# A change to a kernel

A Trainium2 kernel in raw Bass. Each change is traced through the code before it is run; then its result is given, and at the end why.

## The inputs

From the reference program:

~~~python
kernel_name = 'mk_prb_d4_jaxref_r8_629be7'
~~~

The reference program's inputs, by name, type and shape:

~~~text
L0_attn_x: float32 [4, 256, 512]
L0_attn_wq: float32 [512, 512]
L0_attn_wk: float32 [512, 512]
L0_attn_wv: float32 [512, 512]
L0_attn_wo: float32 [512, 512]
L0_ffn_gate_qweight: int32 [64, 1376]
L0_ffn_gate_scales: float32 [4, 1376]
L0_ffn_gate_qzeros: int32 [4, 172]
L0_ffn_gate_g_idx: int32 [512]
L0_ffn_up_qweight: int32 [64, 1376]
L0_ffn_up_scales: float32 [4, 1376]
L0_ffn_up_qzeros: int32 [4, 172]
L0_ffn_up_g_idx: int32 [512]
L0_ffn_down_qweight: int32 [172, 512]
L0_ffn_down_scales: float32 [10, 512]
L0_ffn_down_qzeros: int32 [10, 64]
L0_ffn_down_g_idx: int32 [1376]
L1_attn_w_qkv: float32 [768, 512]
L1_attn_b_qkv: float32 [768]
L1_attn_w_o: float32 [512, 512]
L1_attn_b_o: float32 [512]
L1_ffn_W_gate: float32 [1376, 512]
L1_ffn_W_up: float32 [1376, 512]
L1_ffn_W_down: float32 [512, 1376]
L2_attn_Wq: float32 [512, 4096]
L2_attn_bq: float32 [4096]
L2_attn_Wk: float32 [512, 4096]
L2_attn_bk: float32 [4096]
L2_attn_Wv: float32 [512, 4096]
L2_attn_bv: float32 [4096]
L2_attn_Wo: float32 [4096, 512]
L2_attn_bo: float32 [512]
L2_attn_gq: float32 [4096]
L2_attn_gk: float32 [4096]
L2_ffn_w1: float32 [1376, 512]
L2_ffn_w3: float32 [1376, 512]
L2_ffn_w2: float32 [512, 1376]
L2_ffn_lora_A1: float32 [16, 512]
L2_ffn_lora_B1: float32 [1376, 16]
L2_ffn_lora_A3: float32 [16, 512]
L2_ffn_lora_B3: float32 [1376, 16]
L2_ffn_lora_A2: float32 [16, 1376]
L2_ffn_lora_B2: float32 [512, 16]
L3_attn_wq_w: float32 [512, 512]
L3_attn_wq_b: float32 [512]
L3_attn_wk_w: float32 [16, 512]
L3_attn_wk_b: float32 [16]
L3_attn_wv_w: float32 [16, 512]
L3_attn_wv_b: float32 [16]
L3_attn_wo_w: float32 [512, 512]
L3_attn_wo_b: float32 [512]
L3_ffn_w1: float32 [1792, 512]
L3_ffn_w1_scale: float32 [14, 4]
L3_ffn_w3: float32 [1792, 512]
L3_ffn_w3_scale: float32 [14, 4]
L3_ffn_w2: float32 [512, 1792]
L3_ffn_w2_scale: float32 [4, 14]
~~~

## The kernel

This version passes the check below. Parts that the changes do not touch are left out, as marked.

~~~python
from contextlib import ExitStack
import numpy as np
import concourse.bass as bass
from concourse import mybir
P = 128
BATCH, SEQ, D = 4, 256, 512
TOK = BATCH * SEQ
HALF = 512
NH = TOK // HALF
KT = D // P
SLOTS = 4
HEADS, HD = 32, 16
HPC = P // HD
QC = HEADS // HPC
RING = 11
KV1 = 8
PACK = 8
# ... lines 18 to 26 left out
RANK = 16
# ... lines 28 to 43 left out
C_PAIR = 1546
C_LORA = 1548
C_GROUP, C_GROUPS, C_LAST, C_ZERO, C_PART2, C_PART3 = range(1552, 1558)
C_NEG = 1560
C_WIDTH = 1568
LORA_PARTS = ((1, 1, 2, 2, 3, 1), (1, 2, 1, 2, 1, 3))
LORA_ROWS = RANK * 6
def constants():
# ... lines 52 to 59 left out
    half = ang[:, np.arange(P) % (HD // 2)].T
# ... lines 61 to 65 left out
    for side, kinds in enumerate(LORA_PARTS):
        kind = np.repeat(np.array(kinds), RANK)
# ... lines 68 to 70 left out
    for _, row, groups in TABLES:
        for part in range(4):
# ... lines 73 to 80 left out
        self.sem, self.by = sem, by
        self.count = 1
    def reserve(self, n):
        base = self.count
        self.count += n
        return base
# ... lines 87 to 89 left out
def build(nc, t, out):
    ctx = ExitStack()
    with ctx:
        def sb(name, shape, dt=F32):
            return ctx.enter_context(nc.sbuf_tensor(name, shape, dt))
        signals = []
        def sig(name, by):
            signals.append(Signal(ctx.enter_context(nc.semaphore(name)), by))
            return signals[-1]
# ... lines 99 to 102 left out
        cst = sb("cst", [P, C_WIDTH])
# ... lines 104 to 116 left out
        xT = sb("xT", [P, KT, TOK])
        xn_hi = sb("xn_hi", [P, KT, TOK], F32R)
        with ExitStack() as own:
            _, st_top, st_inv, st_o = [own.enter_context(nc.sbuf_tensor(n, s, F32)) for n, s in (
                ("st_pad0", [P, TOK]), ("st_top", [P, 2, 2, P]), ("st_inv", [P, SEQ]), ("st_o", [P, 2, SEQ]))]
        xn_lo = sb("xn_lo", [P, KT, TOK], F32R)
        nat = sb("nat", [P, SLOTS, D])
        with ExitStack() as own:
            p_front = own.enter_context(nc.sbuf_tensor("p_front", [P, 2 * SLOTS, 512], F32))
        w_hi = sb("w_hi", [P, SLOTS, D], F32R)
        w_lo = sb("w_lo", [P, SLOTS, D], F32R)
        arena_at = nc.sbuf_base
        def arena(*tensors):
            with ExitStack() as own:
                made = [own.enter_context(nc.sbuf_tensor(n, s, *(dt or [F32]))) for n, s, *dt in tensors]
            assert nc.sbuf_base == arena_at
            return made
        F11, F14 = -(-F0 // P), F3 // P
        x_nat, = arena(("x_nat", [P, TOK // P, D]))
        cen, sq, inv = arena(("cen", [P, KT, TOK]), ("sq", [P, KT, TOK]), ("inv", [P, TOK]))
        HOT = dict(gate=0, up=D, down=2 * D)
        h0_hi, h0_lo, sgf0, hot16, table, deq, hot_f, scale_f, zero_i = arena(
            ("h0_hi", [P, F11, TOK], F32R), ("h0_lo", [P, F11, TOK], F32R), ("sgf0", [P, 2, NH, HALF]),
            ("hot16", [P, 2 * D + F11 * P], BF16), ("table", [P, 2, F0], BF16), ("deq", [P, 2, D]),
            ("hot_f", [P, F0]), ("scale_f", [P, F0]), ("zero_i", [P, PACK, F0 // PACK], I32))
        _, _, wrapped, packed = arena(("h0", [P, F11, TOK]), ("h0_too", [P, F11, TOK]), ("wrapped", [P, F0]),
                                      ("packed", [P, F0 // PACK], I32))
        h1_hi, h1_lo, sgf1 = arena(
            ("h1_hi", [P, F11, TOK], F32R), ("h1_lo", [P, F11, TOK], F32R), ("sgf1", [P, 2, NH, HALF]))
        LORA_W = F11 * P
        PAD2 = (229344 - arena_at - 4 * (2 * F11 * TOK + 4 * HALF) - 2 * F0 - 4 * LORA_W - 4 * D - 2 * D - 8 * LORA_W) // 32 * 8
        h2_hi, h2_lo, sgf2, a2st, _, bst, ast, b2st, lora_f1, lora_f0 = arena(
            ("h2_hi", [P, F11, TOK], F32R), ("h2_lo", [P, F11, TOK], F32R), ("sgf2", [P, 2, NH, HALF]),
# ... lines 150 to 152 left out
        lora_f = (lora_f0, lora_f1)
        h3_hi, h3_lo, sgf3 = arena(
            ("h3_hi", [P, F14, TOK], F32R), ("h3_lo", [P, F14, TOK], F32R), ("sgf3", [P, 2, NH, HALF]))
        ST = 2 * HD
        STACK = 3
        ROWS = STACK * ST
        PAIRS = HPC // 2
# ... lines 160 to 172 stand in the diff
            ("st_p", [P, RING - 2 * SLOTS, 512]))
        _, st_lo, _, st_k, km_hi, km_lo, st_v = arena(
            ("st_hi2", [P, QC, TOK], F32R), ("st_lo", [P, QC, TOK], F32R), ("st_slot0", [P, QC, PAIRS, SEQ]),
            ("st_k", [P, 1, TOK]), ("km_hi", [P, 2, HALF], F32R), ("km_lo", [P, 2, HALF], F32R), ("st_v", [P, 1, TOK]))
        km = (km_hi, km_lo), (xn_hi[:, 0, :].rearrange("p (i t) -> p i t", i=2), xn_lo[:, 0, :].rearrange("p (i t) -> p i t", i=2))
        heads0, heads1 = Stage(), Stage()
        for x, n_v, made in ((heads0, QC, (at_rows, at_p, at_top, at_inv, at_o, xn_hi, xn_lo)),
# ... lines 180 to 182 left out
            x.val = x.rows[:, :].rearrange("p (t c j w) -> p t c j w", t=TOK // P, c=n_v, j=PAIRS)
        heads0.tiles = [(kind, c, at_x[:, (QC * n + c) % SLOTS, :]) for n, kind in enumerate("kqv") for c in range(QC)]
        heads1.tiles = [("k", 0, st_k[:, 0, :])] + [("q", c, st_q[:, c, :]) for c in range(QC)] + [("v", 0, st_v[:, 0, :])]
        heads1.split_k = [(km[half][0][:, i, :], km[half][1][:, i, :], st_k[:, 0, half * HALF:(half + 1) * HALF], i, half)
                          for half in range(NH) for i in range(2)]
        rms, ssq, raw2, sq2, rms_rows = arena(
            ("rms", [P, 2, TOK]), ("ssq", [P, 2, TOK]), ("raw2", [P, SLOTS, TOK]), ("sq2", [P, SLOTS, TOK]),
            ("rms_rows", [P, 2, TOK // P]))
        (rms_, qk_raw, qk_hi, qk_lo, val2, p2, pt2, bv2, o2_hi, o2_lo, wo_nat, wo_hi, wo_lo, small2) = arena(
            ("rms_", [P, 2, TOK]), ("qk_raw", [P, 2, 2, HALF]),
            ("qk_hi", [P, 2, 2, HALF], F32R), ("qk_lo", [P, 2, 2, HALF], F32R),
            ("val2", [P, NH, HALF // P, GRP2 * HD2]), ("p2", [P, 4, 2, SEQ]), ("pt2", [P, 2, 2, SEQ]),
            ("bv2", [P, GRP2]), ("o2_hi", [P, NH, GRP2, HALF], F32R), ("o2_lo", [P, NH, GRP2, HALF], F32R),
            ("wo_nat", [P, KT, GRP2 * P]), ("wo_hi", [P, KT, GRP2 * P], F32R), ("wo_lo", [P, KT, GRP2 * P], F32R),
            ("small2", [P, 4, 8]))
        banks = ctx.enter_context(nc.psum_tensor("banks", [P, 8, 512], F32))
        bank = [banks[:, i, :] for i in range(8)]
# ... lines 200 to 206 stand in the diff
        cst_in = sig("cst_in", "sp")
        tables_in = sig("tables_in", "sp")
        scales_in = sig("scales_in", "sp")
        hot_done = sig("hot_done", "dve")
        zero_done = sig("zero_done", "dve")
        table_clear = sig("table_clear", "pool")
        scale_done = sig("scale_done", "pool")
# ... lines 214 to 218 left out
        loaded = [sig(f"loaded{j}", "sp") for j in range(SLOTS)]
# ... lines 220 to 242 left out
        pt_ready = sig("pt_ready", "pe")
        pt_copied = sig("pt_copied", "dve")
        pv_done = sig("pv_done", "pe")
        o_normed = sig("o_normed", "dve")
        ot_ready = sig("ot_ready", "pe")
        ot_hi = sig("ot_hi", "act")
        ot_lo = sig("ot_lo", "dve")
# ... lines 250 to 257 stand in the diff
        top_copied = sig("top_copied", "act")
        shifted = sig("shifted", "pe")
        q_split = [sig("q_split_dve", "dve"), sig("q_split_pool", "pool")]
        stack_in = [[sig(f"stack{slot}_{pair}_in", "sp") for pair in range(HPC // 2)] for slot in range(2)]
        norm_done = sig("norm_done", "dve")
        xn_done = [sig("xn0_done", "dve"), sig("xn1_done", "pool")]
        v_ready = sig("v_ready", "pe")
# ... lines 265 to 292 left out
        def barrier(eng, stage):
            eng.drain().then_inc(phase, 1)
            eng.wait_ge(phase, 4 * (STAGES.index(stage) + 1))
        def join(sp, stage):
            sp.wait_ge(phase, 4 * (STAGES.index(stage) + 1))
# ... lines 298 to 301 left out
        def at(half):
            return slice(half * HALF, (half + 1) * HALF)
# ... lines 304 to 321 left out
        def sp_slot(sp, s, i):
            if isinstance(i, int) and i < SLOTS or s.mode == "direct":
                sp.wait_ge(lo.sem, s.lo0 + before(i, SLOTS))
            elif s.mode == "dequant":
                sp.wait_ge(centred.sem, s.cen0 + before(i, SLOTS))
            else:
                sp.wait_ge(turned.sem, s.turned0 + before(i, SLOTS))
        def pool_scale(pool, s, i, j, w, factors):
            pool.wait_ge(loaded[j].sem, loaded_count(s, i, j))
            v = nat[:, j, 0:w].rearrange("p (k c) -> p k c", c=P)
            nc.gpsimd.tensor_tensor(v, v, tail_bcast(factors, P), ALU.mult).then_inc(scaled.sem, 1)
        def pe_turn(pe, s, i, j, views, adapter=None):
# ... lines 334 to 338 left out
            for k, v in enumerate(views):
                rows, width = v.shape[0], v.free_size()
                to = turn_bank[j % 2][0:width, k * P:k * P + rows]
# ... lines 342 to 353 left out
        def dve_dequant(dve, s, i, j, parts):
            dve.wait_ge(loaded[j].sem, loaded_count(s, i, j))
            for n, (r, c) in enumerate(parts):
                v = nat[r, j, c].bitcast(I32)
                ins = nc.vector.tensor_scalar(v, v, shift[r, 0:1], 15, ALU.logical_shift_right, ALU.bitwise_and)
            ins.then_inc(unpacked.sem, 1)
# ... lines 360 to 362 left out
            def tiles(ap):
                return ap.rearrange("p (k c) -> p k c", c=P)
            for r, c in parts:
                ins = nc.vector.tensor_tensor(tiles(deq[r, j % 2, c]), tiles(nat[r, j, c].bitcast(I32)),
                                              spread[j % 2][r, c.start // P:c.stop // P, 0, :], ALU.subtract)
            ins.then_inc(centred.sem, 1)
            dve.wait_ge(centred.sem, s.cen0 + i + 1)
            for r, c in parts:
                ins = nc.vector.tensor_tensor(tiles(deq[r, j % 2, c]), tiles(deq[r, j % 2, c]),
                                              spread[j % 2][r, c.start // P:c.stop // P, 1, :], ALU.mult)
            ins.then_inc(dequant.sem, 1)
# ... lines 374 to 379 left out
        def act_hi(act, s, i, j, parts):
            if s.mode == "direct":
                act.wait_ge(loaded[j].sem, loaded_count(s, i, j))
                act.wait_ge(used.sem, s.used0 + before(i, SLOTS))
# ... lines 384 to 388 left out
            for r, c in parts:
                ins = nc.scalar.activation(w_hi[r, j, c], src[r, c], ACT.Copy)
            ins.then_inc(hi.sem, 1)
        def dve_lo(dve, s, i, j, parts):
            dve.wait_ge(hi.sem, s.hi0 + i + 1)
            src = chunk_source(s, j)
            for r, c in parts:
                ins = nc.vector.tensor_tensor(w_lo[r, j, c], src[r, c], w_hi[r, j, c].bitcast(F32), ALU.subtract)
            ins.then_inc(lo.sem, 1)
        def pe_chunk(pe, s, i, j, rows, rhs, to, first=True, last=True, norm=None):
# ... lines 399 to 463 left out
        def pe_start(pe, s):
            pe.wait_ge(cst_in.sem, cst_in.count)
            pe.wait_ge(x_in.sem, x_in.count)
            for half in range(NH):
                for k in range(KT):
                    n = KT * half + k
                    if n >= 2:
                        pe.wait_ge(out_read.sem, s.out0 + n - 1)
# ... lines 472 to 488 left out
        def act_start(act, s):
# ... lines 490 to 494 left out
            for half in range(NH):
                for k in range(KT):
                    n = KT * half + k
                    act.wait_ge(step_a.sem, s.a0 + n + 1)
                    nc.scalar.activation(xT[:, k, at(half)], turn_bank[n % 2][:, :], ACT.Copy).then_inc(out_read.sem, 1)
# ... lines 500 to 503 left out
        def pe_end(pe, s):
            for n in range(TOK // P):
                if n >= 2:
                    pe.wait_ge(out_read.sem, s.out0 + n - 1)
# ... lines 508 to 515 left out
        def sp_end(sp, s):
            for n in range(TOK // P):
                sp.wait_ge(out_read.sem, s.out0 + n + 1)
                sp.dma_start(out_rows[:, n, :], x_nat[:, n, :]).then_inc(io.sem, 16)
            sp.wait_ge(io.sem, io.count + 16 * (TOK // P))
# ... lines 521 to 542 left out
        def dve_norm(dve, s, before=None, opening=None):
# ... lines 544 to 549 left out
            for half in range(NH):
                dve.wait_ge(step_c.sem, s.c0 + NH * KT + half + 1)
                nc.vector.reciprocal(inv[:, at(half)], inv[:, at(half)]).then_inc(step_d.sem, 1)
# ... lines 553 to 566 left out
        def act_norm(act, s, opening=None):
            for n, (half, k) in enumerate(TILES):
                act.wait_ge(step_b.sem, s.b0 + n + 1)
                nc.scalar.activation(sq[:, k, at(half)], cen[:, k, at(half)], ACT.Square).then_inc(step_c.sem, 1)
# ... lines 571 to 576 left out
            for half, k in TILES:
                act.wait_ge(step_d.sem, s.d0 + (KT + 1) * half + k + 2)
                nc.scalar.activation(xn_hi[:, k, at(half)], cen[:, k, at(half)], ACT.Copy).then_inc(step_e.sem, 1)
        def pool_norm(pool, s):
            low_norm(pool, s, 1)
        def plan_up(width, mode, dmas, gate, up, h, sgf, spread=None, adapters=False, scales=None):
# ... lines 583 to 613 left out
        def sp_up(sp, s, opening=False):
# ... lines 615 to 708 left out
        def sp_proj(sp, s, opening=False, adapters=None):
# ... lines 710 to 728 left out
        def pe_proj(pe, s, opening=False):
# ... lines 730 to 736 left out
            def work(i, j, c):
                if c["first"] and c["tile"] >= 2:
                    pe.wait_ge(out_read.sem, s.out0 + 2 * (c["tile"] - 1))
# ... lines 740 to 751 left out
        def act_proj(act, s, opening=False):
            def work(i, j, c):
# ... lines 754 to 757 left out
                for half in range(NH):
# ... lines 759 to 761 left out
                    nc.scalar.activation(dst, acc[c["tile"] % 2][half][0:n, :], ACT.Identity,
                                         bias=0.0 if b is None else b, scale=factor).then_inc(out_read.sem, 1)
# ... lines 764 to 769 left out
        def dve_proj(dve, s, opening=False):
# ... lines 771 to 774 left out
            def work(i, j, c):
# ... lines 776 to 781 left out
                for half in range(NH):
# ... lines 783 to 785 left out
                    if c.get("bias") is None:
                        ins = nc.vector.tensor_tensor(x, a, x, ALU.add)
                    else:
                        ins = nc.vector.scalar_tensor_tensor(x, a, c["bias"], x, ALU.add, ALU.add)
                    ins.then_inc(out_read.sem, 1)
# ... lines 791 to 801 left out
        def nat_views(n, rows=P, last=P):
            return lambda j: [nat[0:rows, j, k * P:k * P + (P if k < n - 1 else last)] for k in range(n)]
        def slot(*index):
# ... lines 805 to 849 left out
        def table_column(n, rows=TABLE_ROWS):
            return cst[0:rows, n:n + 1]
        def dve_zeros(dve):
            r = slice(0, TABLE_ROWS)
            for x in range(PACK):
                ins = nc.vector.tensor_scalar(zero_i[r, x, :], packed[r, :], 32 // PACK * x, 15,
                                              ALU.logical_shift_right, ALU.bitwise_and)
            ins.then_inc(zero_done.sem, 1)
# ... lines 858 to 868 left out
        def dve_hots(dve):
# ... lines 870 to 872 left out
            nc.vector.tensor_scalar(n, h, 0.0, table_column(C_GROUPS), ALU.is_lt, ALU.mult).then_inc(hot_done.sem, 1)
            dve.wait_ge(hot_done.sem, 4)
            nc.vector.tensor_tensor(h, h, n, ALU.add).then_inc(hot_done.sem, 1)
# ... lines 876 to 878 left out
            for name, row, groups in TABLES:
                rows, n_in = slice(row, row + 4 * groups), F0 if name == "down" else D
                nc.vector.tensor_scalar(hot16[rows, HOT[name]:HOT[name] + n_in], hot_f[rows, 0:n_in],
                                        cst[rows, C_GROUP:C_GROUP + 1], None, ALU.is_equal).then_inc(hot_done.sem, 1)
        HOT_DONE, ZERO_DONE, SCALE_DONE = 9, 3, 8
        def pool_scales(pool):
            r = slice(0, TABLE_ROWS)
            v, to = scale_f[r, :], table[r, 1, :]
# ... lines 887 to 889 left out
            nc.gpsimd.tensor_copy(to, v).then_inc(scale_done.sem, 1)
            n = 2
            for mask in (C_PART2, C_PART3):
                pool.wait_ge(scale_done.sem, n)
                nc.gpsimd.tensor_scalar(to, to, table_column(mask), None, ALU.mult).then_inc(scale_done.sem, 1)
                pool.wait_ge(scale_done.sem, n + 1)
                nc.gpsimd.tensor_tensor(v, v, to, ALU.add).then_inc(scale_done.sem, 1)
                pool.wait_ge(scale_done.sem, n + 2)
                nc.gpsimd.tensor_copy(to, v).then_inc(scale_done.sem, 1)
# ... lines 899 to 917 left out
        def pe_heads(pe, proj, i):
            s = proj.heads
            kind, c, x = s.m.tiles[i]
            if kind != "v":
                return
            for half in range(NH):
                n = NH * c + half
                pe.wait_ge(out_read.sem, proj.out0 + NH * i + half + 1)
# ... lines 926 to 931 left out
        def act_heads(act, proj, i):
            s = proj.heads
            if s.split.early[i]:
                if s.rope:
                    act.wait_ge(step_d.sem, s.d0 + NH * (i + 1))
                else:
                    act.wait_ge(out_read.sem, proj.out0 + NH * (i + 1))
                act_split(act, s.split, s.split.early[i])
        def act_tile_free(act, proj, i):
            f = proj.heads.split
            if f.m is heads0 and i >= SLOTS:
                for x in range(2):
                    act.wait_ge(q_split[x].sem, f.q0[x] + i - SLOTS + 1)
        def seqs(ap):
            return ap.rearrange("p (b s) -> p b s", s=SEQ)
        def dve_heads(dve, proj, i):
            s = proj.heads
            kind, c, x = s.m.tiles[i]
            if kind != "v" and s.rope:
                dve_rope(dve, proj, i)
            for half in range(NH) if kind == "v" else ():
                n = NH * c + half
                dve.wait_ge(v_ready.sem, s.vr0 + n + 1)
                if i == s.first_v and half == 0:
                    dve.wait_ge(rows_clear.sem, s.clear + 1)
                rows = bank[6 + n % 2][:, :].rearrange("p (t j e d) -> p t j e d", t=4, j=PAIRS, e=2)
                for e in range(2):
                    ins = nc.vector.tensor_copy(s.m.val[:, 4 * half:4 * half + 4, c, :, 2 * HD * e:2 * HD * e + HD], rows[:, :, :, e, :])
                ins.then_inc(v_copied.sem, 1)
        def dve_rope(dve, proj, i):
            s = proj.heads
            _, _, x = s.m.tiles[i]
            halves = [(NH * i + half, x[:, at(half)], s.m.p[:, half, :]) for half in range(NH)]
            for n, v, rot in halves:
                dve.wait_ge(out_read.sem, proj.out0 + n + 1)
# ... lines 967 to 969 left out
            for n, v, rot in halves:
                dve.wait_ge(step_a.sem, s.a0 + n + 1)
                nc.vector.tensor_tensor(seqs(rot), seqs(rot), bcast(cst[:, s.rope[1]:s.rope[1] + SEQ], 2), ALU.mult)\
                  .then_inc(step_b.sem, 1)
            for n, v, rot in halves:
                dve.wait_ge(step_b.sem, s.b0 + n + 1)
                dve.wait_ge(step_c.sem, s.c0 + n + 1)
                nc.vector.tensor_tensor(v, v, rot, ALU.add).then_inc(step_d.sem, 1)
# ... lines 978 to 984 stand in the diff
                for n in range(NH * i, min(NH * (i + 1), s.turned)):
                    pool.wait_ge(step_a.sem, s.a0 + n + 1)
                    v = seqs(x[:, at(n % NH)])
                    nc.gpsimd.tensor_tensor(v, v, bcast(cst[:, s.rope[0]:s.rope[0] + SEQ], 2), ALU.mult)\
                      .then_inc(step_c.sem, 1)
                if i >= 1:
                    pool_split(pool, s.split, s.split.early[i - 1])
# ... lines 992 to 998 stand in the diff
            ins.then_inc(shift_rows.sem, 1)
        STEPS = 6
        ALL_STEPS = STEPS * QC
        CHUNKS = BATCH * QC
# ... lines 1003 to 1009 stand in the diff
        def att_queries(s, i):
            chunk, seq, slot = att_place(s, i)
            if s.m is heads0:
                return unit_qs[slot][:, :, i % 2 * SEQ:(i % 2 + 1) * SEQ]
            return st_qs[:, slot, chunk]
        def att_keys(s, i):
            chunk, seq, slot = att_place(s, i)
            if s.m is heads0:
                return unit_ks[slot][:, :, :, i % 2 * SEQ:(i % 2 + 1) * SEQ]
            return st_ks[:, :, :, seq * SEQ:(seq + 1) * SEQ]
        def att_p(s, n):
            k = n % RING
            return p_front[:, k, :] if k < 2 * SLOTS else s.m.p[:, k - 2 * SLOTS, :]
        def plan_att(m, split):
            s = Stage()
            n = CHUNKS * STEPS
            s.m, s.split = m, split
            s.sr, s.mx, s.sh, s.ex = (x.reserve(n) for x in (s_ready, max_done, shifted, exp_done))
            s.tt, s.tc, s.sm, s.on, s.th, s.tl = (x.reserve(CHUNKS) for x in (
# ... lines 1029 to 1035 stand in the diff
            return s
        def sp_stack(sp, s, slot, stacks, parts, pair):
            rows = slice(pair * ST, (pair + 1) * ST)
            for x in range(STACK):
                sp.dma_start(stacks[x * ST:(x + 1) * ST].bitcast(F32), parts[x][rows].bitcast(F32))\
                  .then_inc(stack_in[slot][pair].sem, 16)
        def sp_q_split(sp, s, tiles):
            f = s.split
            sp.wait_ge(split_hi.sem, f.hi0 + max(f.order.index(n) for n in tiles) + 1)
            for x in range(2):
                mine = [n for n in f.order if n in range(x, f.n, 2)]
                if any(n in mine for n in tiles):
                    sp.wait_ge(q_split[x].sem, f.q0[x] + max(mine.index(n) for n in tiles if n in mine) + 1)
        def sp_k_split(sp, s, tile):
            f = s.split
# ... lines 1051 to 1082 stand in the diff
                sp_stack(sp, s, half, st_ks[:, pair, :, at(half)], (high, high, low), pair)
            for b in range(BATCH):
                if b == 0:
                    sp_k_split(sp, s, 0)
                    for pair in range(PAIRS):
                        keys(0, pair)
                if b == 1:
                    sp_k_split(sp, s, 1)
                    for pair in range(PAIRS):
                        sp.wait_ge(stack_in[0][pair].sem, s.si[0][pair] + s.loads * 16)
                    for pair in range(PAIRS):
                        keys(1, pair)
                if b >= 2:
                    sp.wait_ge(shifted.sem, s.sh + ALL_STEPS * (b - 1))
                sp_q_split(sp, s, [n for n in range(len(SPLIT_Q)) if SPLIT_Q[n][1] == b * SEQ // HALF])
                qh, ql = (x[:, :, b * SEQ:(b + 1) * SEQ] for x in (s.m.hi, s.m.lo))
                for pair in range(PAIRS):
                    sp_stack(sp, s, b % 2, st_qs[:, b % 2, :, pair], (qh, ql, qh), pair)
        SPLIT_Q = [(c, half) for half in range(NH) for c in range(QC)]
        def plan_split(heads):
            s = Stage()
            s.heads_in, s.m = heads, heads.m
            s.n = NH * 2 * QC if s.m is heads0 else len(SPLIT_Q)
            n_k = 0 if s.m is heads0 else len(s.m.split_k)
            s.hi0 = split_hi.reserve(n_k + s.n)
# ... lines 1108 to 1114 stand in the diff
                s.early = [[("k", 0), ("k", 1)]] + [[c, QC + c] for c in range(QC)] + [[]]
                s.late = [("k", 2), ("k", 3)]
            s.order = [x for chunk in s.early for x in chunk] + s.late
            heads.split = s
# ... lines 1119 to 1133 stand in the diff
                    ins = nc.scalar.activation(high, k, ACT.Copy, scale=cst[:, C_PAIR + i:C_PAIR + i + 1])
                ins.then_inc(split_hi.sem, 1)
        def low_split(eng, e, s, n):
            q, hi, lo = q_parts(s, n)
            eng.wait_ge(split_hi.sem, s.hi0 + s.order.index(n) + 1)
            e.tensor_tensor(lo, q, hi.bitcast(F32), ALU.subtract).then_inc(q_split[n % 2].sem, 1)
        def dve_split(dve, s, parts):
            for x in parts:
# ... lines 1142 to 1144 left out
                else:
                    high, low, k, i, tile = s.m.split_k[x[1]]
                    dve.wait_ge(split_hi.sem, s.hi0 + s.order.index(x) + 1)
                    nc.vector.scalar_tensor_tensor(low, k, cst[:, C_PAIR + i:C_PAIR + i + 1], high.bitcast(F32),
                                                   ALU.mult, ALU.subtract).then_inc(k_split.sem, 1)
# ... lines 1150 to 1157 left out
        def pe_att(pe, s):
            def scores(i, part):
                qt, h, nh = step_heads(part)
                n = STEPS * i + part
                chunk, seq, slot = att_place(s, i)
                if n >= 3:
                    pe.wait_ge(max_done.sem, s.mx + n - 2)
# ... lines 1165 to 1171 stand in the diff
                for pair in range(h // 2, (h + nh) // 2):
                    to = o[:, 2 * pair - h:2 * pair - h + 2, :]
                    nc.tensor.matmul(to, att_queries(s, i)[0:ROWS, pair, qt * P:(qt + 1) * P],
                                     att_keys(s, i)[0:ROWS, pair, :, 0:keys], start=True, stop=False)
                    mm = nc.tensor.matmul(to[:, :, qt * P:keys], ident16[:, :], bcast(mask16[:, :], 2), start=False, stop=True)
                mm.then_inc(s_ready.sem, 1)
            def tops(i):
                pe.wait_ge(max_done.sem, s.mx + STEPS * (i + 1))
# ... lines 1180 to 1184 left out
            def shift(i, part):
                n = STEPS * i + part
# ... lines 1187 to 1190 left out
                if n == 0:
                    pe.wait_ge(shift_rows.sem, s.split.heads_in.neg + 1)
                o = bank[3 + n % 2]
                keys, queries = att_keys(s, i), att_queries(s, i)
                heads = 2 if part < PAIRS else 4
                nc.tensor.matmul(o.rearrange("p (h q) -> p h q", h=heads)[:, :, 0:P], mask16[:, :], bcast(ident16[:, :], heads),
                                 start=True, stop=False, skip_group_check=True)
                if part < PAIRS:
# ... lines 1199 to 1201 left out
                else:
                    for x in range(4):
                        h = 4 * (part - PAIRS) + x
                        mm = nc.tensor.matmul(o[:, x * P:(x + 1) * P], keys[:, h // 2, h % 2, P:SEQ],
                                              queries[:, h // 2, P:SEQ], start=False, stop=x == 3, skip_group_check=True)
                mm.then_inc(shifted.sem, 1)
            def values(i, kb):
                chunk, seq, slot = att_place(s, i)
                pe.wait_ge(exp_done.sem, s.ex + STEPS * i + (STEPS if kb else PAIRS))
# ... lines 1211 to 1213 left out
                for e in range(2):
                    for kind in range(2):
# ... lines 1216 to 1244 left out
        def dve_att(dve, s):
# ... lines 1246 to 1259 left out
            def norm(i):
# ... lines 1261 to 1263 left out
                nc.vector.tensor_tensor(s.m.o[:, i % 2, :], bank[6 + i % 2][:, 0:SEQ], s.m.inv[:, :], ALU.mult)\
                  .then_inc(o_normed.sem, 1)
            nc.vector.memset(s.m.top[:, :, :, 0:ROWS], 0.0)
            nc.vector.memset(s.m.top[:, :, :, ROWS + HPC:P], 0.0)
            for part in range(STEPS):
                top(0, part)
            for i in range(-1, CHUNKS + 1):
# ... lines 1271 to 1274 left out
                for part in range(3, STEPS) if inside(i + 2) else ():
# ... lines 1276 to 1278 left out
        def att_out(s, x, i):
            chunk, seq, _ = att_place(s, i)
            return x[:, chunk, seq * SEQ:(seq + 1) * SEQ]
        def act_att(act, s):
            def shift_queries(i):
                act.wait_ge(top_turned.sem, s.tt + i + 1)
                nc.scalar.activation(att_queries(s, i)[ROWS:P, :, :], bcast(bank[5][ROWS:P, i % 2 * SEQ:(i % 2 + 1) * SEQ], PAIRS),
# ... lines 1286 to 1289 left out
            def exps(i, part):
                n = STEPS * i + part
                act.wait_ge(shifted.sem, s.sh + n + 1)
                if n >= RING:
                    was, part_was = divmod(n - RING, STEPS)
                    act.wait_ge(pv_done.sem, s.pv + 2 * was + (2 if part_was >= PAIRS else 1))
                nc.scalar.activation(att_p(s, n), bank[3 + n % 2][:, :], ACT.Exp).then_inc(exp_done.sem, 1)
            for i in range(-1, CHUNKS + 2):
                if inside(i + 1):
                    shift_queries(i + 1)
                if inside(i - 2):
                    high_part(i - 2)
                for part in range(STEPS) if inside(i + 1) else ():
                    exps(i + 1, part)
        def pool_att(pool, s):
            def low_part(i):
# ... lines 1306 to 1311 stand in the diff
            s = plan_chunks(2 * H2, "direct", 1)
            n = 4 * H2
            s.half00, s.sq0, s.ssq0 = half0.reserve(2 * H2), sq_done.reserve(n), ssq_done.reserve(n + 1) + 1
            s.small0 = small.reserve(2 * H2)
            s.raw0 = [x.reserve(2 * H2) for x in raw_done]
            s.st0 = [x.reserve(16 * H2 // 2) for x in stored]
            s.rounds, s.tail = H2 // 2, 0
            return s
        def sp_qk2(sp, s, opening=False):
# ... lines 1321 to 1330 left out
            for j in range(SLOTS) if not opening else ():
# ... lines 1332 to 1337 left out
        def act_qk2(act, s, opening=False):
            def work(i, j, h):
                for half in range(NH):
# ... lines 1341 to 1346 left out
                    nc.scalar.activation(sq2[:, j, at(half)], acc[j % 2][half][:, :], ACT.Square,
                                         bias=b2s[:, j:j + 1]).then_inc(sq_done.sem, 1)
            up_rounds(act, s, lambda i, j, h: act_hi(act, s, i, j, ALL), work, opening)
        def dve_qk2(dve, s, opening=False):
            def ahead(i, j, h):
                nc.vector.tensor_scalar(b2s[:, j:j + 1], cols2[:, j % 2, bass.ds(h, 1)], 0.0, None, ALU.add)\
                  .then_inc(small.sem, 1)
                dve_lo(dve, s, i, j, ALL)
            def work(i, j, h):
                for half in range(NH):
# ... lines 1357 to 1359 left out
                    nc.vector.tensor_scalar(raw2[:, j, at(half)], acc[j % 2][half][:, :],
                                            cols2[:, j % 2, bass.ds(h, 1)], cols2[:, 3 + j % 2, bass.ds(h, 1)],
                                            ALU.add, ALU.mult).then_inc(raw_done[j % 2].sem, 1)
            up_rounds(dve, s, ahead, work, opening)
        def pool_qk2(pool, s, opening=False):
            def work(i, j, h):
                for half in range(NH):
# ... lines 1367 to 1369 left out
                    nc.gpsimd.tensor_tensor(v, v, sq2[:, j, at(half)], ALU.add).then_inc(ssq_done.sem, 1)
# ... lines 1371 to 1404 left out
        def dve_rms(dve, s):
# ... lines 1406 to 1411 left out
            nc.vector.tensor_scalar(q, q, float(1.0 / np.sqrt(HD2)), None, ALU.mult).then_inc(step_c.sem, 1)
# ... lines 1413 to 1455 left out
        def sp_att2(sp, s):
# ... lines 1457 to 1467 left out
            def load_qk(g, e):
# ... lines 1469 to 1471 left out
                half, x, _ = place(2 * e)
# ... lines 1473 to 1491 left out
        def pe_att2(pe, s):
            def scores(g, n):
                i = GSTEPS * g + n
                _, x, b = place(n)
# ... lines 1496 to 1528 left out
            def project(g, n):
# ... lines 1530 to 1532 left out
                if part == 0:
                    if real(i - 2, s.o):
                        pe.wait_ge(out_read.sem, s.out0 + i - 1)
# ... lines 1536 to 1571 left out
        def act_att2(act, s, opening=False):
# ... lines 1573 to 1582 left out
            def split_qk(g, e):
                q = 8 * g + e
                act.wait_ge(qk_scaled.sem, s.qs + q + 1)
# ... lines 1586 to 1588 left out
            def exps(g, n):
# ... lines 1590 to 1593 left out
                for qt in range(2):
                    ins = nc.scalar.activation(p2[:, n % 4, qt, :], bank[n % 2][:, qt * SEQ:(qt + 1) * SEQ], ACT.Exp,
                                               bias=small2[:, n % 4, qt:qt + 1], accum_out=small2[:, n % 4, 2 + qt:3 + qt])
                ins.then_inc(exp_done.sem, 1)
# ... lines 1598 to 1638 left out
        def dve_att2(dve, s, opening=False):
            def norm(g, n):
# ... lines 1641 to 1644 left out
                nc.vector.tensor_tensor(p2[:, n % 4, :, :], p2[:, n % 4, :, :], tail_bcast(small2[:, n % 4, 4:6], SEQ),
                                        ALU.mult).then_inc(norm_done.sem, 1)
# ... lines 1647 to 1664 left out
            def add(g, n):
# ... lines 1666 to 1669 left out
            def split(hi_sem, count, hi_part, lo_part, src, lo_sem):
                dve.wait_ge(hi_sem, count)
                nc.vector.tensor_tensor(lo_part, src, hi_part.bitcast(F32), ALU.subtract).then_inc(lo_sem, 1)
            def split_wv(g, ks):
                for k in ks:
                    split(hi.sem, s.hi0 + KT * g + k + 1, w_hi[:, k, :], w_lo[:, k, :], nat[:, k, :], lo.sem)
            def body(g):
                for n in range(GSTEPS):
# ... lines 1678 to 1698 left out
                    if n in WO_SPLIT and real(g, GROUPS2):
                        m = WO_SPLIT.index(n)
                        split(wo_hi_done.sem, s.wh + KT * g + m + 1, wo_hi[:, m, :], wo_lo[:, m, :], wo_nat[:, m, :],
# ... lines 1702 to 1706 left out
        def pool_att2(pool, s):
            def scale_qk(g, e):
                q = 8 * g + e
                pool.wait_ge(qk_in[e % 2].sem, s.qi[e % 2] + 64 * g + 16 * (e // 2 + 1))
                half, _, _ = place(2 * e)
                v = qk_raw[:, e % 2, :, :]
                nc.gpsimd.tensor_tensor(v, v, rms[:, :, at(half)], ALU.mult).then_inc(qk_scaled.sem, 1)
# ... lines 1714 to 1745 left out
        def pool_adapter(pool, s, ops=None):
            width = s.to.shape[1]
            v, to = lora_f[s.buf][0:LORA_ROWS, 0:width], s.to[0:LORA_ROWS, :]
            for n in ops or range(s.ops):
# ... lines 1750 to 1753 left out
                part, kind = divmod(n - s.side, 3)
                mask = cst[0:LORA_ROWS, C_LORA + 2 * s.side + max(part, 0):C_LORA + 2 * s.side + max(part, 0) + 1]
                if part < 0:
                    nc.gpsimd.tensor_scalar(v, v, LORA, None, ALU.mult).then_inc(adapter_split.sem, 1)
                elif kind == 0:
                    nc.gpsimd.tensor_copy(to, v).then_inc(adapter_split.sem, 1)
                elif kind == 1:
                    nc.gpsimd.tensor_scalar(to, to, mask, None, ALU.mult).then_inc(adapter_split.sem, 1)
                else:
                    nc.gpsimd.tensor_tensor(v, v, to, ALU.add).then_inc(adapter_split.sem, 1)
# ... lines 1764 to 1773 left out
        def qkv0():
            found = []
            for kind, c, x in heads0.tiles:
                found.append(rows_chunk(t[f"L0_attn_w{kind}"], c * P, tile=len(found),
                                        to=dest(x, None, HD ** -0.5 if kind == "k" else 1.0)))
# ... lines 1779 to 1853 left out
        def _(sp):
# ... lines 1855 to 1899 left out
        def _(pe):
# ... lines 1901 to 1968 left out
        def _(act):
# ... lines 1970 to 2042 left out
        def _(dve):
# ... lines 2044 to 2113 left out
        def _(pool):
# ... lines 2115 to 2177 left out
def kernel(**inputs):
# ... lines 2179 to 2182 left out
    cst, shift = constants()
# ... lines 2184 to 2189 left out
~~~

## The check

Each version is built for the chip and then run in the instruction-level simulator with its race detector on. The run must end, and the outputs must be finite and agree with the reference within bounds. A version can fail by a data race, a semaphore race, a deadlock, NaN or inf, wrong values, a read of memory that it has not written, or a refusal by the build. The simulator fills memory that was never written with NaN and refuses most reads of bytes that still belong to an earlier tile. The race detector takes semaphore waits and drains, with what follows from them, as order. Queue order serves between TensorE's matmuls and transposes, except in the row-tile case below; on another engine it does not order a compute instruction's write after an earlier compute instruction's read, whatever the distance. It also counts as data races, when nothing orders them, two engines on one PSUM bank and 32-partition quadrant, reads included; two matmuls from different row tiles of one tiling mode into one bank and quadrant; and two Pool instructions in which different Q7 cores both read or both write the same 16 partitions, the cores being counted from each operand's start partition. A wait on an engine's compute instruction covers its earlier compute instructions. Most reads of SBUF or PSUM bytes last written under another tensor's name are refused, padding included.

## Change 1, to the kernel above

~~~diff
--- before.py
+++ after.py
@@ -160,13 +160,15 @@
         UNITS = NH * QC
         def rows_width(n_v):
             return TOK // P * n_v * PAIRS * 3 * HD
-        at_x, stage_hi, stage_lo, qs0, ks0, qs1, ks1, at_rows, at_p, at_top, at_inv, at_o = arena(
-            ("at_x", [P, SLOTS, TOK]), ("stage_hi", [P, SLOTS, HALF], F32R), ("stage_lo", [P, SLOTS, HALF], F32R),
+        at_x, stage, qs0, ks0, qs1, ks1, at_rows, at_p, at_top, at_inv, at_o = arena(
+            ("at_x", [P, SLOTS, TOK]), ("stage", [P, 2, 2, TOK], F32R),
             ("qs0", [P, PAIRS, HALF], F32R), ("ks0", [P, PAIRS, 2, HALF], F32R),
             ("qs1", [P, PAIRS, HALF], F32R), ("ks1", [P, PAIRS, 2, HALF], F32R),
             ("at_rows", [P, rows_width(QC)]), ("at_p", [P, RING - 2 * SLOTS, 512]), ("at_top", [P, 2, 2, P]),
             ("at_inv", [P, SEQ]), ("at_o", [P, 2, SEQ]))
-        unit_qs, unit_ks = (qs0, qs1), (ks0, ks1)
+        qs2, ks2 = arena(("qs2", [P, PAIRS, HALF], F32R), ("ks2", [P, PAIRS, 2, HALF], F32R))
+        unit_qs, unit_ks = (qs0, qs1, qs2), (ks0, ks1, ks2)
+        UNIT_SLOTS, UNIT_LOADS = 3, 9
         st_hi, st_q, st_qs, st_ks, st_rows, st_p = arena(
             ("st_hi", [P, QC, TOK], F32R), ("st_q", [P, QC, TOK]), ("st_qs", [P, 2, QC, PAIRS, SEQ], F32R),
             ("st_ks", [P, PAIRS, 2, TOK], F32R), ("st_rows", [P, rows_width(1)]),
@@ -200,7 +202,7 @@
         spread = [banks[:, i:i + 2, :].rearrange("p b (k x c) -> p (b k) x c", k=2, x=2) for i in (0, 6)]
         turn_bank = [bank[0], bank[1]]
         acc = [[bank[2], bank[3]], [bank[4], bank[5]]]
-        head_dram = nc.dram_tensor("head_scratch", (2, UNITS, 2, ST, PAIRS, HALF), F32).ap()
+        head_dram = nc.dram_tensor("head_scratch", (2, QC, ST, PAIRS, 2, TOK), F32).ap()
         qk_dram = nc.dram_tensor("qk_scratch", (H2, 2, P, TOK), F32).ap()
         phase = ctx.enter_context(nc.semaphore("phase"))
         x_in = sig("x_in", "sp")
@@ -250,8 +252,9 @@
         stored = [sig(f"stored{j}", "sp") for j in range(SLOTS)]
         split_hi = sig("split_hi", "act")
         k_split = sig("k_split", "dve")
-        stage_out = [sig(f"stage_out{j}", "sp") for j in range(SLOTS)]
-        unit_in = [sig(f"unit{slot}_in", "sp") for slot in range(2)]
+        stage_out = [sig(f"stage_out{j}", "sp") for j in range(2)]
+        unit_in = [sig(f"unit{slot}_in", "sp") for slot in range(UNIT_SLOTS)]
+        slot_clear = sig("slot_clear", "pool")
         rows_clear = sig("rows_clear", "pool")
         shift_rows = sig("shift_rows", "act")
         top_turned = sig("top_turned", "pe")
@@ -978,7 +981,7 @@
         def pool_heads(pool, proj):
             s = proj.heads
             if s.m is heads0:
-                for stacks in unit_ks:
+                for stacks in unit_ks[0:2]:
                     nc.gpsimd.memset(stacks[0:ROWS, :, :, :].bitcast(F32), 0.0)
             nc.gpsimd.memset(s.m.rows[:, :], 0.0).then_inc(rows_clear.sem, 1)
             for i, (kind, c, x) in enumerate(s.m.tiles):
@@ -992,7 +995,7 @@
         def act_shift_rows(act, s):
             rows = slice(ROWS, P)
             for h in range(HPC):
-                to = [stacks[rows, h // 2, h % 2, :] for stacks in unit_ks] if s.m is heads0 else \
+                to = [stacks[rows, h // 2, h % 2, :] for stacks in unit_ks[0:2]] if s.m is heads0 else \
                      [st_ks[rows, h // 2, h % 2, at(half)] for half in range(NH)]
                 for x in to:
                     ins = nc.scalar.activation(x, cst[rows, 0:HALF], ACT.Identity, bias=cst[rows, C_NEG + h:C_NEG + h + 1], scale=0.0)
@@ -1003,7 +1006,7 @@
         def att_place(s, i):
             if s.m is heads0:
                 u = i // 2
-                return u % QC, 2 * (u // QC) + i % 2, u % 2
+                return u % QC, 2 * (u // QC) + i % 2, u % UNIT_SLOTS
             it, c = divmod(i, 2 * QC)
             seq = 2 * it + c // QC
             return c % QC, seq, seq % 2
@@ -1029,7 +1032,8 @@
                 top_turned, top_copied, small, o_normed, ot_hi, ot_lo))
             s.pv = pv_done.reserve(2 * CHUNKS)
             if m is heads0:
-                s.units = [x.reserve(16 * 8 * UNITS // 2) for x in unit_in]
+                s.units = [x.reserve(16 * UNIT_LOADS * len(range(slot, UNITS, UNIT_SLOTS))) for slot, x in enumerate(unit_in)]
+                s.clear = slot_clear.reserve(1)
             else:
                 s.loads, s.per = 2 * STACK, STACK
                 s.si = [[x.reserve(16 * (s.loads + s.per)) for x in stack_in[slot]] for slot in range(2)]
@@ -1051,32 +1055,33 @@
             sp.wait_ge(split_hi.sem, f.hi0 + f.order.index(("k", 2 * tile + 1)) + 1)
             sp.wait_ge(k_split.sem, f.k0 + 2 * (tile + 1))
         def sp_stage(sp, f, i):
-            for n in range(NH * i, NH * (i + 1)):
-                kind, c, _ = heads0.tiles[i]
-                sp.wait_ge(q_split[n % 2].sem, f.q0[n % 2] + n // 2 + 1)
-                to = head_dram["kq".index(kind), n % NH * QC + c]
-                for part, stage in enumerate((stage_hi, stage_lo)):
-                    sp.dma_start(to[part].rearrange("r j c -> j r c"), stage[:, n % SLOTS, :].bitcast(F32))\
-                      .then_inc(stage_out[n % SLOTS].sem, 16)
+            kind, c, _ = heads0.tiles[i]
+            for x in range(2):
+                sp.wait_ge(q_split[x].sem, f.q0[x] + i + 1)
+            sp.dma_start(head_dram["kq".index(kind), c].rearrange("r j x t -> j r (x t)"),
+                         stage[:, i % 2].rearrange("p x t -> p (x t)").bitcast(F32)).then_inc(stage_out[i % 2].sem, 16)
         def sp_units(sp, s):
             f = s.split
             for u in range(UNITS):
                 half, c = divmod(u, QC)
-                slot = u % 2
+                slot = u % UNIT_SLOTS
                 if u == 0:
                     sp.wait_ge(rows_clear.sem, f.heads_in.clear + 1)
-                for n in (NH * c + half, NH * (QC + c) + half):
-                    sp.wait_ge(stage_out[n % SLOTS].sem, f.out0[n % SLOTS] + 32 * (n // SLOTS + 1))
-                if u >= 2:
-                    sp.wait_ge(shifted.sem, s.sh + 2 * STEPS * (u - 1))
-                k, q = head_dram[0, u], head_dram[1, u]
+                if u == 2:
+                    sp.wait_ge(slot_clear.sem, s.clear + 1)
+                for n in (c, QC + c):
+                    sp.wait_ge(stage_out[n % 2].sem, f.out0[n % 2] + 16 * (n // 2 + 1))
+                if u >= UNIT_SLOTS:
+                    sp.wait_ge(shifted.sem, s.sh + 2 * STEPS * (u - UNIT_SLOTS + 1))
+                k, q = (head_dram[x, c, :, :, :, at(half)] for x in range(2))
                 qs, ks = unit_qs[slot], unit_ks[slot]
-                sp.dma_start(qs[0:2 * ST, :, :].bitcast(F32), q.rearrange("x r j c -> (x r) j c")).then_inc(unit_in[slot].sem, 16)
-                sp.dma_start(qs[2 * ST:3 * ST, :, :].bitcast(F32), q[0]).then_inc(unit_in[slot].sem, 16)
+                for x, part in enumerate((0, 1, 0)):
+                    sp.dma_start(qs[x * ST:(x + 1) * ST, :, :].bitcast(F32), q[:, :, part, :]).then_inc(unit_in[slot].sem, 16)
                 for x, part in enumerate((0, 0, 1)):
                     for e in range(2):
                         rows = slice(x * ST + e * HD, x * ST + (e + 1) * HD)
-                        sp.dma_start(ks[rows, :, e, :].bitcast(F32), k[part, e * HD:(e + 1) * HD]).then_inc(unit_in[slot].sem, 16)
+                        sp.dma_start(ks[rows, :, e, :].bitcast(F32), k[e * HD:(e + 1) * HD, :, part, :])\
+                          .then_inc(unit_in[slot].sem, 16)
         def sp_att(sp, s):
             def keys(half, pair):
                 high, low = km[half]
@@ -1108,7 +1113,7 @@
             s.k0 = k_split.reserve(n_k)
             s.q0 = [x.reserve(s.n // 2) for x in q_split]
             if s.m is heads0:
-                s.out0 = [x.reserve(16 * 2 * s.n // SLOTS) for x in stage_out]
+                s.out0 = [x.reserve(16 * s.n // 4) for x in stage_out]
                 s.early = [[NH * i, NH * i + 1] for i in range(2 * QC)] + [[]] * QC
                 s.late = []
             else:
@@ -1119,15 +1124,16 @@
             return s
         def q_parts(s, n):
             if s.m is heads0:
-                return s.m.tiles[n // NH][2][:, at(n % NH)], stage_hi[:, n % SLOTS, :], stage_lo[:, n % SLOTS, :]
+                x = stage[:, n // NH % 2, :, at(n % NH)]
+                return s.m.tiles[n // NH][2][:, at(n % NH)], x[:, 0, :], x[:, 1, :]
             c, half = SPLIT_Q[n]
             return st_q[:, c, at(half)], s.m.hi[:, c, at(half)], s.m.lo[:, c, at(half)]
         def act_split(act, s, parts):
             for x in parts:
                 if x in range(s.n):
                     q, hi, lo = q_parts(s, x)
-                    if s.m is heads0 and x >= SLOTS:
-                        act.wait_ge(stage_out[x % SLOTS].sem, s.out0[x % SLOTS] + 32 * (x // SLOTS))
+                    if s.m is heads0 and x >= 2 * NH:
+                        act.wait_ge(stage_out[x // NH % 2].sem, s.out0[x // NH % 2] + 16 * (x // NH // 2))
                     ins = nc.scalar.activation(hi, q, ACT.Copy)
                 else:
                     high, low, k, i, tile = s.m.split_k[x[1]]
@@ -1165,7 +1171,7 @@
                 o = bank[n % 3][:, :].rearrange("p (h k) -> p h k", h=nh)
                 keys = (qt + 1) * P
                 if s.m is heads0 and i % 2 == 0 and part == 0:
-                    pe.wait_ge(unit_in[slot].sem, s.units[slot] + 16 * 8 * (i // 4 + 1))
+                    pe.wait_ge(unit_in[slot].sem, s.units[slot] + 16 * UNIT_LOADS * (i // 2 // UNIT_SLOTS + 1))
                 for pair in range(h // 2, (h + nh) // 2):
                     if s.m is heads1 and chunk == 0 and part < 2:
                         pe.wait_ge(stack_in[slot][pair].sem, s.si[slot][pair] + 16 * (s.loads + s.per * (seq // 2)))
@@ -1306,6 +1312,15 @@
                 pool.wait_ge(ot_hi.sem, s.th + i + 1)
                 nc.gpsimd.tensor_tensor(att_out(s, s.m.lo, i), s.m.o[:, i % 2, :], att_out(s, s.m.hi, i).bitcast(F32), ALU.subtract)\
                   .then_inc(ot_lo.sem, 1)
+            if s.m is heads0:
+                for x in range(2):
+                    pool.wait_ge(stage_out[x].sem, s.split.out0[x] + 16 * QC)
+                nc.gpsimd.memset(ks2[0:ROWS, :, :, :].bitcast(F32), 0.0)
+                rows = slice(ROWS, P)
+                for h in range(HPC):
+                    ins = nc.gpsimd.tensor_scalar(ks2[rows, h // 2, h % 2, :], cst[rows, 0:HALF], 0.0,
+                                                  cst[rows, C_NEG + h:C_NEG + h + 1], ALU.mult, ALU.add)
+                ins.then_inc(slot_clear.sem, 1)
             for i in range(CHUNKS):
                 low_part(i)
         def plan_qk2():
~~~

### Trace

1. Diff, in order.
   - Arena: `stage_hi` and `stage_lo` become `stage [P,2,2,TOK]`. New `qs2` and `ks2` sit at the arena base, with `UNIT_SLOTS=3` and `UNIT_LOADS=9`.
   - `head_dram` becomes (2, QC, ST, PAIRS, 2, TOK).
   - Semaphores: two `stage_out`, three `unit_in`, new `slot_clear` (Pool).
   - `pool_heads` and `act_shift_rows` are limited to `unit_ks[0:2]`.
   - `att_place` returns slot u % 3. `plan_att` makes new reserves.
   - `sp_stage` issues one DMA per tile. `sp_units` gets new waits and nine loads per unit.
   - `plan_split`, `q_parts` and `act_split` move to two stage slots.
   - `pe_att` has a new unit wait.
   - `pool_att` adds two waits, a memset of `ks2[0:ROWS]`, and eight `tensor_scalar` on partitions 96:128.

2. Bytes per partition. HPC = 8, PAIRS = 4, QC = 4, ROWS = 96. Formerly 8192 + 8192 for the two stages; now 2·2·1024·4 = 16384. Later tensors of that arena do not move, so no space is added. `qs2` takes bytes 0..8191 and `ks2` 8192..24575. `at_x` is bytes 0..16383, 4096 per slot. So `qs2` lies on `at_x` slots 0 and 1, and `ks2` on slots 2 and 3 plus `stage[:,0]` (16384..24575).

3. Is the staging shape right? The source is `stage[:, i % 2]` flattened, [128, 2048]. The destination is "j r (x t)", 4·32 rows of 2048, with x and t adjacent in DRAM. Element counts match, and p = 32j + r as before. The reader takes `head_dram[x, c, :, :, :, at(half)]`, then `q[:, :, part, :]` = (32, 4, 512), into `qs[x*ST:(x+1)*ST]` = (32, 4, 512). Shapes and high/low parts (0,1,0) against keys (0,0,1) agree.

4. Stage counts. s.n = 16; the reserve is 16·16/4 = 64 per semaphore, for four tiles each (i = 0,2,4,6 and 1,3,5,7). `sp_stage` waits `q_split[x] >= q0 + i + 1`; parts 2i and 2i+1 give one increment each. Reuse at tile 2: x = 4, 4//2//2 = 1, so ACT waits for 16. At tile 7: x = 14, 14//2//2 = 3, wait 48, that is, tiles 1, 3 and 5 stored. The low splits wait `split_hi`, hence follow ACT's wait. Two DMAs never share a stage semaphore in flight, because the next store needs splits that waited for the previous one. No semaphore race here.

5. Unit counts. Slots hold 3, 3 and 2 units, each with 3 + 6 = 9 loads. PE at u = 0 waits for 144; at u = 4 (slot 1), 4//3 + 1 = 2 gives 288; at u = 7 (slot 1), 3 gives 432. Reuse at u = 3 waits for 12 shifted steps, exactly unit 0; at u = 7, 60 steps, units 0 to 4, where unit 4 is the last user of slot 1. Loads of unit 7 follow PE's use of unit 4, and PE waited for those loads. Closed.

6. Who writes slot 2 first? `ks2` rows 0:96 get the memset and then the diagonal loads; rows 96:128 get the tensor_scalars; `qs2` rows 0:96 get the loads, and rows 96:128 get ACT's `shift_queries`. All bytes are written under the new names. The operands are SBUF, with an immediate 0.0 and a [32,1] pointer; values are cst·0 + neg, the same as ACT's scale 0.0 with bias. C_NEG + 7 = 1567 is inside C_WIDTH. Legal for Pool.

7. Can the new wait deadlock? Pool waits for `stage_out[x] + 64`, needing all eight stores. Those need Pool's own splits, which `pool_heads` issues one tile behind; the last (i = 7) comes at i = 8, before `pool_att`. SP's unit 2 waits for `slot_clear`. The SP body that sets stores before units is left out, but nothing printed closes a cycle.

8. Is old data in `at_x` dead when Pool clears `ks2`? Tiles 0..3 are k, 4..7 q, 8..11 v, in slots i % 4. The v tiles 10 and 11 occupy slots 2 and 3, under `ks2`; tiles 8 and 9 lie under `qs2`. ACT writes them and PE reads them in `pe_heads`. Pool's added waits are only `stage_out`, which tell of k and q tiles up to 7. Tiles 8..11 follow, and no v signal (`out_read`, `v_ready`, `v_copied`) is waited for in the added block. SP's qs2 load at u = 2 waits for `slot_clear`, `stage_out`, and nothing about v. Only a phase barrier between projection and attention would order these. The calls in the engine bodies are left out. The `shift_rows` wait at n == 0 in `pe_att` would be redundant after such a barrier, which hints that there is none, but does not prove it. Open, leaning to a race.

9. ACT's write of `qs2[96:128]` at i = 4 waits for `top_turned`, a PE instruction issued after the v transposes, and a wait covers that engine's earlier ones. This one is ordered.

10. Neighbours of the new Pool instructions. The memset starts at partition 0: cores 0..5 write partitions 0..95. The tensor_scalars start at 96; with cores counted from each operand's start partition, cores 0 and 1 write 96..127. Before them, `low_split` on all 128 partitions has cores 6 and 7 on 96..127; its `q_split` leads to SP's store and to Pool's `stage_out` wait, so it is ordered.

11. After them comes `low_part(0)`: a 128-partition tensor_tensor, cores 6 and 7 writing and reading partitions 96..127. Its wait is `ot_hi >= th + 1`, reached through PE's unit 0. Only SP at u == 2 is printed waiting for `slot_clear`; unit 2 is first attended at i = 4. Pool itself never waits for `slot_clear`. The Trainium skill's GPSIMD page says consecutive Pool instructions are no barrier between Q7 cores. So different cores write (and read) the same 16 partitions: if nothing orders them, under the check's literal wording, a data race. If the detector wants overlapping bytes as well, `ks2` and `xn_lo` do not overlap and this one lapses. The passing code puts this same partition-96 fill for the other slots on ACT in `act_shift_rows`.

12. Weighing. Counts, shapes, space and first writes hold. Two possible order faults remain: the clear of `ks2` and the load of `qs2` over live v tiles (step 8, dependent on an unseen barrier), and the partition-96 Pool writes beside full-width Pool instructions (step 11, independent of that barrier). Both would be data races, and either is met before values are compared. The forecast is a data race; a pass would need a barrier in the left-out bodies and an order for the partition-96 Pool writes.

Verdict before the run: it fails with a data race (chance of passing: 24 in 100).

### Result

The version passed the check. It also gave the right result on a Trainium2 chip.

## Why change 1 passed

A near version failed with a data race:

~~~text
RaceCondition: Single-core race (core 0)
WRITE(ks2) without proper synchronization with prior op READ(stage) that updates stage_out0 to 65, but this WRITE only waited on stage_out0 >= 49. The prior op is SDMA packets on HWDGE queue of SP (qSPDynamicHW) engines 0,1,2,3 (#206 on engine 0).
Prior Instruction I-375 :  SP DMACopy wait:S[q_split_pool]>=8 out=[dt.float32@head_scratch_set+1572864:[[2048, 4], [8192, 32], [1, 2048]]] in=[dt.float32@stage_set:[[4096, 128], [1, 1], [1, 2048]]] queue=qSPDynamicHW mode=Copy oob_is_err=True cce_op=AluOpType.bypass single_packet=False ant_dge_precooked=False  update:S[stage_out0]+=16
[cut]
~~~

From that version to this one:

~~~diff
--- before.py
+++ after.py
@@ -1314,4 +1314,6 @@
                   .then_inc(ot_lo.sem, 1)
             if s.m is heads0:
+                for x in range(2):
+                    pool.wait_ge(stage_out[x].sem, s.split.out0[x] + 16 * QC)
                 nc.gpsimd.memset(ks2[0:ROWS, :, :, :].bitcast(F32), 0.0)
                 rows = slice(ROWS, P)
~~~

The riskiest place is Pool's clear of `ks2`. `qs2` fills arena bytes 0..8191 and `ks2` 8192..24575. `stage` starts at 16384, so `ks2` covers `at_x` slots 2 and 3 and, of `stage`, exactly `stage[:,0]`, which SP stores for tiles 0, 2, 4 and 6.

The added line waits for `s.split.out0[x] + 16 * QC`, or 1 + 64 = 65 on `stage_out0`: all four stores complete.

The near version lacks it, and the message names `WRITE(ks2)` against `READ(stage)`. The DRAM offset 1572864 is 6 × 262144 elements, so the read is the store of `head_dram[1, 2]`, tile 6. Its completion brings 65. The 49 matches 1 + 48, ACT's reuse wait before splitting tile 6, which covers only tiles 0, 2 and 4.

The deciding rule, from the DMA skill page, is that only the full increment of 16 shows a DMA has finished. The stage barrier likely does not help: it counts four drains (`4 * (STAGES.index(stage) + 1)`), while SP's `join` only waits.

That barrier is likely what orders the v tiles in `at_x`, since `eng.drain()` precedes the increment. `stage[:,1]` starts at 24576, beyond `ks2`, so the `x = 1` wait is not needed for this overlap; removing it alone was not run.

The trace in hindsight. Step 8 went wrong. It looked only at `at_x` under `ks2`, although step 2 had placed `ks2` over `stage[:,0]`. The new `stage_out` wait was tested for deadlock in step 7 and never credited with closing that overlap. Step 8 also took the `shift_rows` wait as a hint that no barrier stands between the stages. A redundant wait shows nothing, and the printed `barrier` drains each engine before it counts.

Step 11 rested a race on cores alone. The fill writes `ks2[rows, ...]` and reads `cst`; `low_part` writes `att_out(s, s.m.lo, i)` and reads `s.m.o` and `s.m.hi`. No bytes are shared, and the memset of rows 0:96 is disjoint from the fill of rows 96:128. The check's wording on Pool cores names only partitions, so disjoint bytes did not close the question; that the version passed suggests that the fill is ordered before `low_part(0)`, by `slot_clear`, SP's unit 2 loads, PE and ACT, up to `ot_hi`. Step 11 missed that order. The passing version therefore has neither alleged fault. The counts in steps 4 and 5 hold.

To carry over. When a new buffer is laid over one that DMAs still read, list every old tensor under its bytes, match each DMA's read to a full completion wait and each compute access to a wait or a drain; engine drains do not cover the read of a DMA on SP's queue. Before calling two Pool instructions a core race, check which 16 partitions different cores share and whether a chain of waits orders the two.
